# A change to a kernel

A Trainium2 kernel in raw Bass. Each change is traced through the code before it is run; then its result is given, and at the end why.

## The inputs

From the reference program:

~~~python
kernel_name = 'mk_conv_preact_d4_conv_nchw64_r2_196aa5'
~~~

The reference program's inputs, by name, type and shape:

~~~text
x: float32 [4, 32, 64, 64]
L0_conv_W: float32 [1, 1, 9216, 16]
L0_conv_pw: float32 [16, 32, 1, 1]
L0_conv_pb: float32 [16]
L0_conv_cw: float32 [16, 16, 3, 3]
L0_conv_cb: float32 [16]
L1_conv_weights: float32 [32, 32, 9]
L1_conv_tap_offsets: float32 [9, 2]
L2_conv_gk1: float32 [4, 16, 32, 4, 4]
L2_conv_gk2: float32 [4, 1, 16, 1, 1]
L2_conv_w1: float32 [4, 32, 32, 3, 3]
L2_conv_b1: float32 [4, 32]
L2_conv_gamma1: float32 [4, 32]
L2_conv_beta1: float32 [4, 32]
L2_conv_w2: float32 [4, 32, 32, 3, 3]
L2_conv_b2: float32 [4, 32]
L2_conv_gamma2: float32 [4, 32]
L2_conv_beta2: float32 [4, 32]
L3_conv_w1: float32 [10, 32, 32, 3, 3]
L3_conv_w2: float32 [10, 32, 32, 3, 3]
L3_conv_alpha: float32 [10]
L3_conv_bn1_gamma: float32 [32]
L3_conv_bn1_beta: float32 [32]
L3_conv_bn1_mean: float32 [32]
L3_conv_bn1_var: float32 [32]
L3_conv_bn2_gamma: float32 [32]
L3_conv_bn2_beta: float32 [32]
L3_conv_bn2_mean: float32 [32]
L3_conv_bn2_var: float32 [32]
~~~

## The kernel

This version passes the check below. Parts that the changes do not touch are left out, as marked.

~~~python
from contextlib import ExitStack
import concourse.bass as bass
from concourse import mybir
F32 = mybir.dt.float32
F32R = mybir.dt.float32r
I32 = mybir.dt.int32
ALU = mybir.AluOpType
ACT = mybir.ActivationFunctionType
AX = mybir.AxisListType
B, C, H, W = 4, 32, 64, 64
P = B * C
PIX = H * W
E0 = 16
NE = 4
NM = 10
TAPS = 9
PW = W + 2
PH = 68
CH = 512
# ... lines 20 to 33 stand in the diff
CP_ROWS = 7
QR = 16
QROWS = QR + 2
NIMG = PH * PW
NPIX = B * PIX
WIN = 3
FAR = H + 1
# ... lines 41 to 47 stand in the diff
PIECES = ((0, 8), (8, 11), (11, 19), (19, 27))
STACK_DMA = ((27, 43), (43, 59), (59, 67))
IMG_V = 40
# ... lines 51 to 54 left out
PB, CB, B1, G1, BE1, B2, G2, BE2 = 0, 1, 2, 3, 4, 5, 9, 13
N1G, N1B, N1M, N1V, N2G, N2B, N2M, N2V, AL, DY, DX = 17, 18, 19, 20, 21, 22, 23, 24, 25, 35, 44
NPAR = 53
def build(nc, x, w0, pw, cw, w1, w2a, w2b, w3a, w3b, par, out):
    ctx = ExitStack()
    with ctx:
        cursor = [nc.sbuf_base]
        def sb(name, shape, dt=F32, at=None):
            size = 4
            for n in shape[1:]:
                size *= n
            size = -(-size // 32) * 32
            if at is None:
                at = -(-cursor[0] // 32) * 32
                cursor[0] = at + size
            return nc.alloc_sbuf_tensor_at(name, shape, dt, offset=at), at, at + size
        def sem(name):
            return ctx.enter_context(nc.semaphore(name))
        X = sb("X", [P, PIX])[0]
        U, u_at, _ = sb("U", [P, PIX])
        IMG, img_at, _ = sb("IMG", [P, PH * PW])
        PAR = sb("PAR", [P, NPAR])[0]
# ... lines 77 to 81 left out
        MHALF = sb("MHALF", [P, C])[0]
# ... lines 83 to 94 left out
        SROW = sb("SROW", [P, C])[0]
# ... lines 96 to 99 left out
        SDIAG = sb("SDIAG", [P, C])[0]
        EMASK = sb("EMASK", [P, NE])[0]
# ... lines 102 to 127 stand in the diff
        W3 = sb("W3", [P, 2, TAPS, C])[0]
        SKF, skf_at, skf_end = sb("SK", [P, B * NIMG])
# ... lines 130 to 146 left out
        cursor[0] = skf_at
        RE = [sb(f"RE{i}", [P, B, CH])[0] for i in range(2)]
        cursor[0] = skf_end
# ... lines 150 to 153 left out
        assert cursor[0] <= hi_end, (cursor[0], hi_end)
        ps = [ctx.enter_context(nc.psum_tensor(f"ps{i}", [P, CH], F32)) for i in range(8)]
        x_in = [sem(f"x_in{i}") for i in range(4)]
# ... lines 157 to 162 stand in the diff
        w3_in_sbuf = sem("w3_in_sbuf")
        w3_mixed = sem("w3_mixed")
# ... lines 165 to 167 left out
        rstd_ready = sem("rstd_ready")
        coef_ready = sem("coef_ready")
# ... lines 170 to 186 stand in the diff
        sums_transposed = sem("sums_transposed")
        x1_done = sem("x1_done")
# ... lines 189 to 227 left out
        out_rows_done = sem("out_rows_done")
        x3_shifted = sem("x3_shifted")
# ... lines 230 to 236 stand in the diff
        far_strip = sem("far_strip")
        far_window = sem("far_window")
        far_conv = sem("far_conv")
        far_added = sem("far_added")
# ... lines 241 to 252 stand in the diff
            return HQ[32 * q:32 * q + 32, b0:b1, r * PW:(r + n) * PW].rearrange("p b (r c) -> p b r c", c=PW)[:, :, :, 1:1 + W]
        def half_rows(b, h):
            return HQ[:, b, (1 + h * CR) * PW:(1 + (h + 1) * CR) * PW].rearrange("p (r c) -> p r c", c=PW)[:, :, 1:1 + W]
# ... lines 256 to 262 left out
        def copy_rows(queue, part):
            r0, r1 = STACK_DMA[part]
            a, n = r0 * PW, (r1 - r0 - 1) * PW + W
            for b in range(B):
                for g in range(4):
                    queue.dma_start(SK[32 * g:32 * g + 32, b, a:a + n], IMG[32 * b:32 * b + 32, a + g:a + g + n]).then_inc(stack1_by_dma[part], 16)
        def relu_px(i):
            r0, r1 = RELU_ROWS[i]
# ... lines 271 to 276 stand in the diff
            for i in range(4):
                sp.dma_start(X[:, i * 1024:(i + 1) * 1024], x[:, i * 1024:(i + 1) * 1024]).then_inc(x_in[i], 16)
# ... lines 279 to 341 stand in the diff
            sp.wait_ge(image_by_vector, 2)
            copy_rows(sp, 1)
            for g in range(4):
                p = slice(32 * g, 32 * g + 32)
                sp.dma_start(W2A[p, :, :].rearrange("p (x d) n -> p x (d n)", x=3), w2a.rearrange("(x c) d n -> c x (d n)", x=3)).then_inc(w_l2, 16)
                sp.dma_start(W2B[p, :, :].rearrange("p (x d) o -> p x (d o)", x=3), w2b[:, g, :, :].rearrange("(x c) d o -> c x (d o)", x=3)).then_inc(w_l2, 16)
            for n in range(NCH):
                k = 2 * (n % 4) + 1 - n // 4
                sp.wait_ge(out_rows_done, n + 1)
                sp.dma_start(out[:, k * CH:(k + 1) * CH], OT[n % 4][:, :]).then_inc(out_written[n % 4], 16)
            for i in range(4):
                sp.wait_ge(out_written[i], 16 * NCH // 4)
        @block.gpsimd
        def _(gp):
            n = [0]
            def step(ins):
# ... lines 358 to 392 stand in the diff
            lim, flo, fra, within = (OFF[:, i, :] for i in range(4))
            step(gp.tensor_scalar(lim, off, float(-FAR), float(FAR), ALU.max, ALU.min))
# ... lines 395 to 454 left out
            for i, (g, be, m, v) in enumerate(((N1G, N1B, N1M, N1V), (N2G, N2B, N2M, N2V))):
# ... lines 456 to 459 left out
                step(gp.tensor_tensor(sh, PAR[:, m:m + 1], sc, ALU.mult))
                step(gp.tensor_tensor(sh, PAR[:, be:be + 1], sh, ALU.subtract))
# ... lines 462 to 468 stand in the diff
            rstd(2)
            gp.wait_ge(far_known, 1)
# ... lines 471 to 474 left out
            for m in (CP[:, :], HP[:, :, :], HQ[:, :, :]):
                gp.memset(m, 0.0).then_inc(zeroed, 1)
            rstd(3)
            gp.wait_ge(w3_in_sbuf, 4)
            gp.tensor_tensor(W3[:, 0, :, :], W3[:, 0, :, :], SROW[:, :].rearrange("p (a o) -> p a o", a=1).broadcast_to([P, TAPS, C]),
                             ALU.mult).then_inc(w3_mixed, 1)
            gp.wait_ge(bn_input_ready, 1)
            gp.tensor_tensor(Q2[:, 7, 1:2], Q2[:, 7, 0:1], MHALF[:, 0:1], ALU.pow).then_inc(bn_power_done, 1)
            gp.wait_ge(bn_input_ready, 4)
            gp.tensor_tensor(Q2[:, 4, :], Q2[:, 3, :], MHALF[:, 0:NE], ALU.pow).then_inc(bn_power_done, 1)
# ... lines 485 to 497 left out
            gp.tensor_tensor(EC[:, :, :, :], edge(U).rearrange("p (a r) c -> p a r c", a=1).broadcast_to([P, NE, H - 7, 2]),
                             Z[:, :, 6 * W:7 * W:W - 1].rearrange("p e (a c) -> p e a c", a=1).broadcast_to([P, NE, H - 7, 2]), ALU.add).then_inc(edge_cols_step, 1)
# ... lines 500 to 506 left out
            gp.tensor_tensor(edge(X), edge(X), EC[:, 0, :, :], ALU.add).then_inc(edge_cols_added, 1)
# ... lines 508 to 516 left out
            gp.tensor_tensor(X[:, 0:6 * W], X[:, 0:6 * W], T2[0][:, 0:6 * W], ALU.add).then_inc(edge_rows_added, 1)
            gp.tensor_tensor(X[:, (H - 1) * W:PIX], X[:, (H - 1) * W:PIX], T2[0][:, 6 * W:7 * W], ALU.add).then_inc(edge_rows_added, 1)
            rstd(4)
# ... lines 520 to 550 stand in the diff
            act.wait_ge(coef_ready, 1)
            for r0, r1 in ((26, 42), (10, 26)):
                norm(rows(IMG, 1 + r0, r1 - r0), r0, r1).then_inc(image_by_scalar, 1)
# ... lines 554 to 558 left out
            act.wait_ge(zeroed, Z_IMAGE)
# ... lines 560 to 563 left out
            act.wait_ge(zeroed, Z_LATER)
            act.activation(U[:, :], X[:, :], ACT.Identity, bias=NMR[:, 0:1], scale=RS[:, 0:1]).then_inc(norm2_done, 1)
            act.wait_ge(w3_summed, 1)
            for x in range(3):
                act.activation(W3[:, :, 3 * x:3 * x + 3, :], ps[4 + x][:, 0:6 * C].rearrange("p (i t o) -> p i t o", i=2, o=C), ACT.Copy).then_inc(w3_in_sbuf, 1)
            act.activation(SROW[:, :], ps[4][:, 6 * C:7 * C], ACT.Copy).then_inc(w3_in_sbuf, 1)
            act.wait_ge(bn1_ready, 1)
            for b in (1, 3):
                act.activation(hidden_rows(b, 1, 5), ps[b][:, 0:5 * W].rearrange("p (r c) -> p r c", c=W), ACT.Relu, bias=Q2[:, 7, 3:4],
                               scale=Q2[:, 7, 2:3]).then_inc(hidden_by_scalar, 1)
# ... lines 574 to 577 left out
            for i in range(N_RELU):
                _, m = relu_px(i)
# ... lines 580 to 587 left out
                elif 2 <= i < 2 + NE:
                    act.wait_ge(edge_rows_step, i - 1)
                    act.activation(T2[Z_ORDER[i - 2]][:, 0:7 * W], T2[Z_ORDER[i - 2]][:, 0:7 * W], ACT.Relu).then_inc(edge_rows_relu, 1)
            act.wait_ge(coef_ready, 3)
            norm(rows(IMG, 1 + IMG_V, H - IMG_V), IMG_V, H).then_inc(image_by_scalar, 1)
# ... lines 593 to 595 left out
            act.activation(X[:, :], X[:, :], ACT.Identity, bias=S3[:, 3:4]).then_inc(x3_shifted, 1)
            for h in range(2):
                act.wait_ge(conv3_done, h + 1)
                for b in range(2):
                    act.activation(half_rows(b, h), ps[4 * h + b][:, :].rearrange("p (r c) -> p r c", c=W), ACT.Relu,
                                   bias=S3[:, 1:2]).then_inc(hidden3_by_scalar, 1)
                act.wait_ge(hidden3_by_scalar, 2 * h + 2)
                for q in range(3):
                    if h == 0:
                        act.activation(quarter_rows(q, 0, 2, QR + 1, 1), quarter_rows(q + 1, 0, 2, 1, 1), ACT.Copy).then_inc(halo_by_scalar, 1)
                    else:
# ... lines 607 to 684 stand in the diff
                    for b in range(B):
                        ins = pe.matmul(ps[k % 4][32 * b:32 * b + 32, :], wt(y), rows(SK[:, b, :], k * CR + y, CR, 0),
                                        start=(y == 0), stop=(y == slots - 1))
                ins.then_inc(done, 1)
            def copy_piece(n):
# ... lines 690 to 693 left out
                for b in range(B):
                    p = slice(32 * b, 32 * b + 32)
# ... lines 696 to 702 stand in the diff
            pe.wait_ge(image_by_vector, 1)
            copy_piece(0)
# ... lines 705 to 771 left out
            for i in range(N_RELU):
                if i + 1 < N_RELU:
                    copy_experts(i + 1)
                _, m = relu_px(i)
# ... lines 776 to 815 left out
        def _(ve):
            n = [0]
            def step(ins):
                n[0] += 1
                ins.then_inc(vector_step, 1)
                ve.wait_ge(vector_step, n[0])
            def coefs(k):
                step(ve.bn_aggr(MV[:, :], ST[:, :, :]))
                ve.tensor_scalar(VE[:, :], MV[:, 1:2], EPS, None, ALU.add).then_inc(var_ready, 1)
                ve.wait_ge(rstd_ready, k)
# ... lines 826 to 828 left out
            for k in range(NCH):
                if k % 2 == 0:
                    ve.wait_ge(x_in[k // 2], 16)
                ins = ve.bn_stats(ST[:, k, :], X[:, k * CH:(k + 1) * CH])
            step(ins)
# ... lines 834 to 899 stand in the diff
                                        MV[p, 0:1], RS[p, 0:1], ALU.subtract, ALU.mult)
            coefs(2)
            norm(rows(IMG, 1, 10), 0, 10).then_inc(image_by_vector, 1)
            norm(rows(IMG, 43, H - 42), 42, H).then_inc(image_by_vector, 1)
# ... lines 904 to 910 left out
            def add2(k):
                ve.wait_ge(conv1_done, k + 1)
                xs = X[:, k * CH:(k + 1) * CH]
                ve.tensor_tensor(xs, ps[k % 4][:, :], xs, ALU.add).then_inc(x2_done, 1)
# ... lines 915 to 919 left out
            with ve.If(far > 0):
# ... lines 921 to 927 left out
                with ve.Fori(0, TAPS) as tap:
# ... lines 929 to 936 left out
                    with ve.Fori(0, NCH) as k:
# ... lines 938 to 943 left out
                        xs = X[:, bass.ds(k * CH, CH)]
# ... lines 945 to 1012 left out
            def relu_share(i):
                _, m = relu_px(i)
# ... lines 1015 to 1023 left out
            for i in range(N_RELU):
# ... lines 1025 to 1034 left out
                xs = inner(X[:, r0 * W:r1 * W], r1 - r0)
# ... lines 1036 to 1096 left out
    ins, args = {}, []
# ... lines 1098 to 1104 left out
~~~

## The check

Each version is built for the chip and then run in the instruction-level simulator with its race detector on. The run must end, and the outputs must be finite and agree with the reference within bounds. A version can fail by a data race, a semaphore race, a deadlock, NaN or inf, wrong values, a read of memory that it has not written, or a refusal by the build. The simulator fills memory that was never written with NaN and refuses most reads of bytes that still belong to an earlier tile. The race detector takes semaphore waits and drains, with what follows from them, as order. Queue order serves between TensorE's matmuls and transposes, except in the row-tile case below; on another engine it does not order a compute instruction's write after an earlier compute instruction's read, whatever the distance. It also counts as data races, when nothing orders them, two engines on one PSUM bank and 32-partition quadrant, reads included; two matmuls from different row tiles of one tiling mode into one bank and quadrant; and two Pool instructions in which different Q7 cores both read or both write the same 16 partitions, the cores being counted from each operand's start partition. A wait on an engine's compute instruction covers its earlier compute instructions. Most reads of SBUF or PSUM bytes last written under another tensor's name are refused, padding included.

## Change 1, to the kernel above

~~~diff
--- before.py
+++ after.py
@@ -20,14 +20,17 @@
 NCH = PIX // CH
 CR = CH // W
 EPS = 1e-5
-NT = H * PW // P
-STRIP_T = 5
-SL = STRIP_T * P
-S0 = SL + 2 * PW
+NT = PIX // P
+STRIP_T = 4
+SL = CR * W
+S0 = (CR // 2 + 1) * W
 TIT = 2 * STRIP_T
 STEPS = NT // TIT
-REST = NT - STEPS * TIT
-NDMA = 21
+NHI = 12
+NREST = 25
+NFIX = 6
+QP = 9
+PL = (H + 2) // 2 * W
 CROWS = 8
 REP = H - CROWS + 1
 HR = CROWS + 2
@@ -41,7 +44,7 @@
 FROWS = 2 * FAR + H + 1
 FCOLS = 2 * FAR + PW + 1
 Z_DIAG = 2
-Z_BORDER = Z_DIAG + 1 + 2 * 3 + 1
+Z_BORDER = Z_DIAG + 1 + 2 * 2 + 1
 Z_WEIGHT = Z_BORDER
 Z_IMAGE = Z_WEIGHT + 3
 Z_LATER = Z_IMAGE + 3
@@ -102,26 +105,27 @@
         ID = sb("ID", [P, P])[0]
         S3 = sb("S3", [P, 8])[0]
         top = cursor[0]
-        HI = sb("HI", [P, PH * PW], F32R)[0]
-        LO = sb("LO", [P, PH * PW], F32R)[0]
-        P1 = sb("P1", [P, PH * PW])[0]
-        HS = [sb(f"HS{i}", [P, B, S0], F32R)[0] for i in range(2)]
-        LS = [sb(f"LS{i}", [P, B, S0], F32R)[0] for i in range(2)]
-        TS = [sb("TS0", [96, B, SL], F32R, at=img_at)[0], sb("TS1", [96, B, SL], F32R, at=u_at)[0]]
+        HI = sb("HI", [P, 2, PL + 2], F32R)[0]
+        LO = sb("LO", [P, 2, PL + 2], F32R)[0]
+        HS = [sb(f"HS{i}", [P, B, 2, S0], F32R)[0] for i in range(2)]
+        LS = [sb(f"LS{i}", [P, B, 2, S0], F32R)[0] for i in range(2)]
+        TS = [sb("TS0", [96, B, 2, SL // 2], F32R, at=img_at)[0], sb("TS1", [96, B, 2, SL // 2], F32R)[0]]
         WA = sb("WA", [P, 3, CH], F32R)[0]
         WB = sb("WB", [P, 3, CH], F32R)[0]
         WC = sb("WC", [96, CH], F32R)[0]
-        PT, pt_at, _ = sb("PT", [P, 4 * CH + 64])
-        RA = sb("RA", [P, 3, CH], at=pt_at)[0]
-        PWB = sb("PWB", [P, 2, B, E0])[0]
-        CWB = sb("CWB", [P, 6, 2, B, E0])[0]
-        PARA, para_at, _ = sb("PARA", [B * E0, H * PW])
-        WR3, _, wr3_end = sb("WR3", [96, NM, 3 * C], at=para_at)
+        PT = sb("PT", [P, 2 * NCH, B, 2, E0])[0]
+        RA = sb("RA", [P, 3, CH])[0]
+        PWB = sb("PWB", [P, 3 * E0])[0]
+        CWB = sb("CWB", [P, 6, 2 * E0])[0]
+        PB8 = sb("PB8", [P, 1])[0]
+        PQ = sb("PQ", [P, B, QP * PW])[0]
+        PO, po_at, _ = sb("PO", [P, 4 * CH])
+        WR3, _, wr3_end = sb("WR3", [96, NM, 3 * C], at=po_at)
         WR3B = sb("WR3B", [96, NM, 3 * C], at=wr3_end)[0]
         PROD = [sb(f"PROD{i}", [P, CH])[0] for i in range(2)]
         RED = [sb(f"RED{i}", [P, P])[0] for i in range(2)]
         assert cursor[0] <= nc.sbuf_usable_end, (cursor[0], nc.sbuf_usable_end)
-        hi_end = cursor[0]
+        hi_end = nc.sbuf_usable_end
         cursor[0] = top
         W2A = sb("W2A", [P, TAPS, NE * C])[0]
         W2B = sb("W2B", [P, TAPS, C])[0]
@@ -157,6 +161,7 @@
         w_pw, w_cw, w_main, w_par, w_l1, w_l2, w_l3 = (sem(f"w_{n}") for n in ("pw", "cw", "main", "par", "l1", "l2", "l3"))
         zeroed = sem("zeroed")
         w0_split = sem("w0_split")
+        w0_moved = sem("w0_moved")
         w1_mixed = sem("w1_mixed")
         mix_ready = sem("mix_ready")
         w3_summed = sem("w3_summed")
@@ -170,17 +175,21 @@
         norm0_done = sem("norm0_done")
         hi_done = sem("hi_done")
         lo_done = sem("lo_done")
-        pw_conv_done = sem("pw_conv_done")
-        p1_lower_done = sem("p1_lower_done")
-        p1_upper_done = sem("p1_upper_done")
+        pw_edge_done = sem("pw_edge_done")
+        pq_by_vector = sem("pq_by_vector")
+        pq_by_scalar = sem("pq_by_scalar")
+        cw_copied = sem("cw_copied")
         para_conv_done = sem("para_conv_done")
-        para_even_done = sem("para_even_done")
-        para_odd_done = sem("para_odd_done")
-        para_pads = sem("para_pads")
+        para_by_vector = sem("para_by_vector")
+        para_by_scalar = sem("para_by_scalar")
         pt_done = sem("pt_done")
-        pt_in_sbuf = sem("pt_in_sbuf")
+        pt_by_vector = sem("pt_by_vector")
+        pt_by_scalar = sem("pt_by_scalar")
+        first_repeat = sem("first_repeat")
         strip_hi = [sem(f"strip_hi{i}") for i in range(2)]
-        strip_ready = [sem(f"strip_ready{i}") for i in range(2)]
+        strip_rest = [sem(f"strip_rest{i}") for i in range(2)]
+        strip_fixed = [sem(f"strip_fixed{i}") for i in range(2)]
+        first_fixed = sem("first_fixed")
         tile_done = sem("tile_done")
         product_done = sem("product_done")
         sum_done = sem("sum_done")
@@ -230,7 +239,6 @@
         out_written = [sem(f"out_written{i}") for i in range(4)]
         stats1_done = sem("stats1_done")
         averaged = sem("averaged")
-        block0_in_sbuf = sem("block0_in_sbuf")
         far_known = sem("far_known")
         far_image = sem("far_image")
         far_weights = sem("far_weights")
@@ -241,12 +249,16 @@
         far_over = sem("far_over")
         def rows(ap, r, n, c=1, w=W):
             return ap[:, r * PW:(r + n) * PW].rearrange("p (r c) -> p r c", c=PW)[:, :, c:c + w]
-        def para_rows(q, h):
-            return PARA[:, 16 * q * PW:16 * (q + 1) * PW].rearrange("p (r h c) -> p r h c", h=2, c=PW)[:, :, h, 0:W]
-        def pw_bank(k):
-            return ps[(6, 7, 0, 1)[k % 4]]
-        def pair_bank(pair):
-            return ps[4 + pair % 4][:, 0:2 * P]
+        def even_odd_rows(b, t, r, n):
+            return U[32 * b:32 * b + 32, :].rearrange("p (r t c) -> p r t c", t=2, c=W)[:, r:r + n, t, :]
+        def pq_rows(b, q, n):
+            return PQ[:, b, q * PW:(q + n) * PW].rearrange("p (r c) -> p r c", c=PW)[:, :, 1:1 + W]
+        def pq_bank(b):
+            return ps[b][:, :].rearrange("p (r c) -> p r c", c=W)
+        def pq_edge_bank(b):
+            return ps[4 + b][:, 0:W].rearrange("p (r c) -> p r c", c=W)
+        def sums_bank(half):
+            return ps[4 + half][:, :]
         def hidden_rows(b, r, n):
             return HP[:, b, r * PW:(r + n) * PW].rearrange("p (r c) -> p r c", c=PW)[:, :, 1:1 + W]
         def quarter_rows(q, b0, b1, r, n):
@@ -271,6 +283,33 @@
             return r0 * W, (r1 - r0) * W
         def copy_bank(i, b):
             return ps[COPY_BANKS[4 * i + b]]
+        def plane_rows(m, k, t):
+            a = 1 + (k * CR // 2 + 1 - t) * W
+            return m[:, t, a:a + CR // 2 * W].rearrange("p (r c) -> p r c", c=W)
+        def chunk_rows(k, t):
+            return U[:, k * CH:(k + 1) * CH].rearrange("p (r t c) -> p r t c", t=2, c=W)[:, :, 1 - t, :]
+        def stack_hi(queue, s, half, batches):
+            for b in batches:
+                for g in range(3):
+                    m = S0 - g // 2
+                    queue.dma_start(HS[half][32 * g:32 * g + 32, b, :, 0:m].bitcast(F32),
+                                    HI[32 * b:32 * b + 32, :, bass.ds(s * (SL // 2) + g, m)].bitcast(F32)).then_inc(strip_hi[half], 16)
+        def stack_lo(queue, s, half):
+            for b in range(B):
+                for g, stack in enumerate((HS, LS)):
+                    queue.dma_start(stack[half][96:128, b, :, :].bitcast(F32),
+                                    LO[32 * b:32 * b + 32, :, bass.ds(s * (SL // 2) + g, S0)].bitcast(F32)).then_inc(strip_rest[half], 16)
+        def stack_third(queue, s, half, batches):
+            m = SL // 2 - 1
+            for b in batches:
+                for dy in (0, 2):
+                    queue.dma_start(TS[half][32 * dy:32 * dy + 32, b, :, 0:m].bitcast(F32),
+                                    LO[32 * b:32 * b + 32, :, bass.ds(s * (SL // 2) + dy // 2 * W + 2, m)].bitcast(F32)).then_inc(strip_rest[half], 16)
+                for h in range(2):
+                    queue.dma_start(TS[half][32:64, b, h, 0:m].bitcast(F32),
+                                    LO[32 * b:32 * b + 32, 1 - h, bass.ds(s * (SL // 2) + h * W + 2, m)].bitcast(F32)).then_inc(strip_rest[half], 16)
+        def wrapped(m, p, c):
+            return m[p, :, :, :].rearrange("p b t (r c) -> p (b t r) c", c=W)[:, :, c:c + 1]
         block = ctx.enter_context(nc.Block())
         @block.sync
         def _(sp):
@@ -279,63 +318,36 @@
             sp.dma_start(PAR[:, :], par).then_inc(w_par, 16)
             sp.wait_ge(zeroed, Z_DIAG)
             for b in range(B):
-                sp.dma_start(PWB[32 * b:32 * b + 32, :, b, :], pw).then_inc(w_pw, 16)
-            for b in range(B):
-                lo, up = slice(16 * b, 16 * b + 16), slice(64 + 16 * b, 80 + 16 * b)
-                for p, slot, h, dy in ((lo, 0, 0, 0), (up, 0, 0, 1), (up, 0, 1, 0), (lo, 3, 0, 2), (lo, 3, 1, 1), (up, 3, 1, 2)):
-                    sp.dma_start(CWB[p, slot:slot + 3, h, b, :], cw[:, dy, :, :]).then_inc(w_cw, 16)
+                sp.dma_start(PWB[32 * b:32 * b + 32, E0:2 * E0], pw[:, 0, :]).then_inc(w_pw, 16)
+            low, high = slice(0, E0), slice(E0, 2 * E0)
+            for p, i, h, dy in ((low, 0, 0, 0), (high, 0, 0, 1), (high, 0, 1, 0), (low, 1, 0, 2), (low, 1, 1, 1), (high, 1, 1, 2)):
+                sp.dma_start(CWB[p, 3 * i:3 * i + 3, E0 * h:E0 * h + E0], cw[:, dy, :, :]).then_inc(w_cw, 16)
             for g in range(3):
                 sp.dma_start(RA[32 * g:32 * g + 32, :, :], w0[g:9:3, :, :].rearrange("t c n -> c t n")).then_inc(w_main, 16)
             sp.dma_start(RA[96:128, :, :], w0[0:9:3, :, :].rearrange("t c n -> c t n")).then_inc(w_main, 16)
-            def stack_hi(s, half, n):
-                m = n + 2 * PW
-                for b in range(B):
-                    for g in range(3):
-                        sp.dma_start(HS[half][32 * g:32 * g + 32, b, 0:m].bitcast(F32),
-                                     HI[32 * b:32 * b + 32, bass.ds(s * SL + g, m)].bitcast(F32)).then_inc(strip_hi[half], 16)
-            def stack_lo(s, half, n):
-                m = n + 2 * PW
-                for b in range(B):
-                    for g, stack in enumerate((HS, LS)):
-                        sp.dma_start(stack[half][96:128, b, 0:m].bitcast(F32),
-                                     LO[32 * b:32 * b + 32, bass.ds(s * SL + g, m)].bitcast(F32)).then_inc(strip_ready[half], 16)
-            def stack_third(s, half, n):
-                for b in range(B):
-                    for dy in range(3):
-                        sp.dma_start(TS[half][32 * dy:32 * dy + 32, b, 0:n].bitcast(F32),
-                                     LO[32 * b:32 * b + 32, bass.ds(s * SL + dy * PW + 2, n)].bitcast(F32)).then_inc(strip_ready[half], 16)
-            def repeat_hi(half, n, count):
-                m = n + 2 * PW
-                sp.wait_ge(strip_hi[half], 16 * 12 * count)
-                sp.dma_start(LS[half][0:96, :, 0:m].bitcast(F32), HS[half][0:96, :, 0:m].bitcast(F32)).then_inc(strip_ready[half], 16)
-            for half in range(2):
-                sp.wait_ge(hi_done, half + 2)
-                stack_hi(half, half, SL)
-                sp.wait_ge(lo_done, half + 2)
-                stack_lo(half, half, SL)
-                if half:
-                    sp.wait_ge(lo_done, NCH)
-                    sp.wait_ge(pw_conv_done, NCH)
-                stack_third(half, half, SL)
-                repeat_hi(half, SL, 1)
-            sp.wait_ge(pt_done, 5)
+            def repeat_hi(half, count):
+                sp.wait_ge(strip_hi[half], 16 * NHI * count)
+                sp.dma_start(LS[half][0:96, :, :, :].bitcast(F32), HS[half][0:96, :, :, :].bitcast(F32)).then_inc(strip_rest[half], 16)
+            sp.wait_ge(hi_done, 3)
+            stack_hi(sp, 0, 0, (0, 1))
+            sp.wait_ge(lo_done, 3)
+            stack_third(sp, 0, 0, range(B))
+            sp.wait_ge(hi_done, 5)
+            stack_hi(sp, 1, 1, range(B))
+            repeat_hi(1, 1)
+            sp.wait_ge(lo_done, 5)
+            stack_third(sp, 1, 1, (2, 3))
+            sp.wait_ge(pt_done, 4)
             sp.dma_start(WR3[:, :, :], w3a).then_inc(w_l3, 16)
             sp.dma_start(WR3B[:, :, :], w3b).then_inc(w_l3, 16)
             for g in range(4):
                 sp.dma_start(W1R[32 * g:32 * g + 32, :, :], w1).then_inc(w_l1, 16)
             with sp.Fori(1, STEPS) as it:
                 for half in range(2):
-                    s = 2 * it + half
                     sp.wait_ge(tile_done, (2 * it + half - 1) * B * STRIP_T)
-                    stack_hi(s, half, SL)
-                    stack_lo(s, half, SL)
-                    stack_third(s, half, SL)
-                    repeat_hi(half, SL, it + 1)
-            sp.wait_ge(tile_done, (2 * STEPS - 1) * B * STRIP_T)
-            stack_hi(2 * STEPS, 0, REST * P)
-            stack_lo(2 * STEPS, 0, REST * P)
-            stack_third(2 * STEPS, 0, REST * P)
-            repeat_hi(0, REST * P, STEPS + 1)
+                    stack_hi(sp, 2 * it + half, half, range(B))
+                    repeat_hi(half, it + 1)
+                    stack_third(sp, 2 * it + half, half, (2, 3))
             sp.wait_ge(zeroed, Z_IMAGE)
             sp.wait_ge(image_by_scalar, 1)
             copy_rows(sp, 0)
@@ -358,35 +370,56 @@
                 n[0] += 1
                 ins.then_inc(pool_step, 1)
                 gp.wait_ge(pool_step, n[0])
-            gp.memset(PWB[:, :, :, :], 0.0).then_inc(zeroed, 1)
-            gp.memset(CWB[:, :, :, :], 0.0).then_inc(zeroed, 1)
-            gp.memset(P1[:, :], 0.0).then_inc(zeroed, 1)
-            gp.memset(PARA[:, :].rearrange("p (r c) -> p r c", c=PW)[:, :, W:PW], 0.0).then_inc(para_pads, 1)
+            gp.memset(PWB[:, :], 0.0).then_inc(zeroed, 1)
+            gp.memset(CWB[:, :, :], 0.0).then_inc(zeroed, 1)
+            gp.memset(PQ[:, :, :], 0.0).then_inc(zeroed, 1)
             def clear_border(m):
                 gp.memset(m[:, 0:PW + 1].bitcast(F32), 0.0).then_inc(zeroed, 1)
                 gp.memset(m[:, PW + W + 1:(H + 1) * PW + W + 1].bitcast(F32).rearrange("p (r c) -> p r c", c=PW)[:, :, 0:PW - W], 0.0).then_inc(zeroed, 1)
                 gp.memset(m[:, (H + 1) * PW + 1:PH * PW].bitcast(F32), 0.0).then_inc(zeroed, 1)
-            clear_border(HI)
-            clear_border(LO)
+            for m in (HI, LO):
+                gp.memset(m[:, :, 0:1 + W].bitcast(F32), 0.0).then_inc(zeroed, 1)
+                gp.memset(m[:, :, 1 + PL - W:PL + 2].bitcast(F32), 0.0).then_inc(zeroed, 1)
             gp.memset(MHALF[:, :], -0.5).then_inc(zeroed, 1)
             step(gp.memset(ID[:, :], 0.0))
             step(gp.affine_select(out=ID[:, :], in_=ID[:, :], compare_op=ALU.not_equal, fill=1.0, base=0,
                                   pattern=[[-1, P]], channel_multiplier=1))
+            step(gp.memset(PB8[:, :], 0.0))
             gp.wait_ge(zeroed, Z_WEIGHT)
+            for half in range(2):
+                step(gp.memset(HS[half][64:96, :, :, S0 - 1:S0].bitcast(F32), 0.0))
+                step(gp.memset(TS[half][:, :, :, SL // 2 - 1:SL // 2].bitcast(F32), 0.0))
+            gp.wait_ge(w_par, 16)
+            step(gp.tensor_copy(PB8[0:112, :], PAR[0:112, PB:PB + 1]))
+            gp.wait_ge(w_cw, 16 * 6)
+            for g in range(1, 4):
+                gp.tensor_copy(CWB[32 * g:32 * g + 32, :, :], CWB[0:32, :, :]).then_inc(cw_copied, 1)
+                gp.wait_ge(cw_copied, g)
             def rstd(k):
                 gp.wait_ge(var_ready, k)
                 gp.tensor_tensor(RS[:, :], VE[:, :], MHALF[:, 0:1], ALU.pow).then_inc(rstd_ready, 1)
                 gp.wait_ge(rstd_ready, k)
             rstd(1)
-            for k in range(NCH):
-                gp.wait_ge(hi_done, k + 1)
-                gp.tensor_tensor(rows(LO, 1 + k * CR, CR), U[:, k * CH:(k + 1) * CH].rearrange("p (r c) -> p r c", c=W),
-                                 rows(HI, 1 + k * CR, CR).bitcast(F32), ALU.subtract).then_inc(lo_done, 1)
+            gp.wait_ge(norm0_done, NCH)
+            def lo(n):
+                k, t = n // 2, 1 - n % 2
+                gp.wait_ge(hi_done, n + 1)
+                gp.tensor_tensor(plane_rows(LO, k, t), chunk_rows(k, t), plane_rows(HI, k, t).bitcast(F32), ALU.subtract).then_inc(lo_done, 1)
+            for n_lo in range(3):
+                lo(n_lo)
+            gp.wait_ge(lo_done, 3)
+            gp.wait_ge(w0_split, 1)
+            gp.tensor_copy(WB[96:128, :, :], WA[32:64, :, :]).then_inc(w0_moved, 1)
+            gp.wait_ge(w0_moved, 1)
+            for dy in range(3):
+                gp.tensor_copy(WC[32 * dy:32 * dy + 32, :], WA[64:96, dy, :]).then_inc(w0_moved, 1)
+                gp.wait_ge(w0_moved, dy + 2)
+            for n_lo in range(3, 2 * NCH):
+                lo(n_lo)
             step(gp.memset(AVG[:, :, :], 0.0))
             for b in range(B):
                 step(gp.affine_select(out=AVG[:, :, :], in_=AVG[:, :, :], compare_op=ALU.not_equal, fill=1.0 / B,
                                       base=-32 * b, pattern=[[0, B], [-1, C]], channel_multiplier=1))
-            gp.wait_ge(w_par, 16)
             for g in range(4):
                 step(gp.memset(XG[32 * g:32 * g + 32, :], float(g)))
             off = PAR[:, DY:DY + 2 * TAPS]
@@ -462,7 +495,7 @@
             step(gp.tensor_scalar(S3[:, 4:5], S3[:, 3:4], -1.0, None, ALU.mult))
             step(gp.tensor_scalar(SDIAG[:, :], AVG[:, 0, :], S3[:, 0:1], None, ALU.mult))
             gp.memset(CT[:, :], 0.0).then_inc(mix_ready, 1)
-            gp.wait_ge(tile_done, 132)
+            gp.wait_ge(tile_done, B * NT)
             gp.wait_ge(x1_done, NCH)
             clear_border(IMG)
             gp.wait_ge(zeroed, Z_IMAGE)
@@ -520,31 +553,51 @@
         @block.scalar
         def _(act):
             act.wait_ge(zeroed, Z_BORDER)
-            def hi(k):
+            def hi(n):
+                k, t = n // 2, 1 - n % 2
                 act.wait_ge(norm0_done, k + 1)
-                act.activation(rows(HI, 1 + k * CR, CR), U[:, k * CH:(k + 1) * CH].rearrange("p (r c) -> p r c", c=W), ACT.Copy).then_inc(hi_done, 1)
-            hi(0)
-            hi(1)
+                act.activation(plane_rows(HI, k, t), chunk_rows(k, t), ACT.Copy).then_inc(hi_done, 1)
+            act.activation(SROW[:, 0:1], MHALF[:, 0:1], ACT.Relu)
+            for n in range(3):
+                hi(n)
+            act.wait_ge(hi_done, 3)
+            stack_hi(act, 0, 0, (2, 3))
             act.wait_ge(w_par, 16)
-            for k in range(NCH):
-                act.wait_ge(pw_conv_done, k + 1)
-                act.activation(rows(P1[0:64, :], 1 + k * CR, CR), pw_bank(k)[0:64, :].rearrange("p (r c) -> p r c", c=W), ACT.Relu,
-                               bias=PAR[0:64, PB:PB + 1]).then_inc(p1_lower_done, 1)
-                if k + 2 < NCH:
-                    hi(k + 2)
-            for q in range(4):
-                act.wait_ge(para_conv_done, q + 1)
-                act.activation(para_rows(q, 0), ps[4 + q % 2][0:64, :].rearrange("p (r c) -> p r c", c=W), ACT.Identity,
-                               bias=PAR[0:64, CB:CB + 1]).then_inc(para_even_done, 1)
-            with act.Fori(0, STEPS) as it:
-                for pair in range(STRIP_T):
-                    act.wait_ge(sums_transposed, it * TIT + 2 * pair + 2)
-                    act.activation(P1[:, bass.ds(it * 2 * SL + pair * 2 * P, 2 * P)], pair_bank(pair), ACT.Copy).then_inc(block0_in_sbuf, 1)
-            for pair in range(2):
-                g = STEPS * TIT + 2 * pair
-                n = min(2, NT - g)
-                act.wait_ge(sums_transposed, g + n)
-                act.activation(P1[:, g * P:(g + n) * P], pair_bank(pair)[:, 0:n * P], ACT.Copy).then_inc(block0_in_sbuf, 1)
+            act.wait_ge(rstd_ready, 1)
+            act.wait_ge(pw_edge_done, 1)
+            for b in range(2):
+                act.activation(pq_rows(b, 0, 8), pq_bank(b), ACT.Relu, bias=PAR[:, PB:PB + 1]).then_inc(pq_by_scalar, 1)
+            for b in range(2):
+                act.activation(pq_rows(b, 8, 1), pq_edge_bank(b), ACT.Relu, bias=PB8[:, 0:1]).then_inc(pq_by_scalar, 1)
+            act.wait_ge(pq_by_scalar, 2)
+            for b in range(2):
+                act.activation(PQ[0:E0, b, 1:1 + W], PQ[0:E0, b, 1:1 + W], ACT.Copy, scale=0.0).then_inc(pq_by_scalar, 1)
+            act.wait_ge(lo_done, 3)
+            stack_lo(act, 0, 0)
+            for j in (0, 2):
+                act.wait_ge(para_conv_done, j + 1)
+                act.activation(PO[:, j * CH:(j + 1) * CH], ps[j][:, :], ACT.Identity, bias=PAR[:, CB:CB + 1]).then_inc(para_by_scalar, 1)
+            for j in (1, 3):
+                act.wait_ge(pt_done, j + 1)
+                act.activation(PT[:, 4 * j:4 * j + 4, :, :, :].rearrange("p u b h e -> p (u b h e)"), ps[4 + j][:, :], ACT.Copy).then_inc(pt_by_scalar, 1)
+            for n in range(3, 2 * NCH):
+                hi(n)
+            def fix(half, count, rest):
+                act.wait_ge(strip_hi[half], 16 * NHI * count)
+                act.wait_ge(strip_rest[half], rest)
+                for m, p, c in ((HS, slice(0, 32), 0), (HS, slice(64, 96), W - 1), (HS, slice(96, 128), 0),
+                                (LS, slice(0, 32), 0), (LS, slice(64, 96), W - 1), (TS, slice(0, 96), W - 1)):
+                    act.activation(wrapped(m[half], p, c), wrapped(m[half], p, c).bitcast(F32), ACT.Copy, scale=0.0).then_inc(strip_fixed[half], 1)
+            act.wait_ge(lo_done, 5)
+            stack_lo(act, 1, 1)
+            stack_third(act, 1, 1, (0, 1))
+            fix(1, 1, 16 * NREST)
+            with act.Fori(1, STEPS) as it:
+                for half in range(2):
+                    act.wait_ge(tile_done, (2 * it + half - 1) * B * STRIP_T)
+                    stack_lo(act, 2 * it + half, half)
+                    stack_third(act, 2 * it + half, half, (0, 1))
+                    fix(half, it + 1, 16 * NREST * it + (16 * (NREST - 1) if half == 0 else 16 * NREST))
             def norm(out_ap, k0, k1, p=slice(0, P), c0=0, c1=W):
                 return act.activation(out_ap, X[p, k0 * W:k1 * W].rearrange("p (r c) -> p r c", c=W)[:, :, c0:c1], ACT.Identity,
                                       bias=NMR[p, 0:1], scale=RS[p, 0:1])
@@ -607,78 +660,94 @@
                         act.activation(quarter_rows(q + 1, 0, 2, 0, 1), quarter_rows(q, 0, 2, QR, 1), ACT.Copy).then_inc(halo_by_scalar, 1)
         @block.tensor
         def _(pe):
+            def fill_x(n):
+                for _ in range(n):
+                    pe.matmul(ps[7][:, W:W + 256], X[:, 0:P], X[:, 0:256], start=True, stop=True)
+            pe.wait_ge(x_in[0], 16)
+            fill_x(12)
             pe.wait_ge(w_pw, 64)
-            for k in range(NCH):
-                pe.wait_ge(norm0_done, k + 1)
-                if k >= 4:
-                    pe.wait_ge(p1_lower_done, k - 3)
-                    pe.wait_ge(p1_upper_done, k - 3)
-                pe.matmul(pw_bank(k)[:, :], PWB[:, :, :, :], U[:, k * CH:(k + 1) * CH], start=True, stop=True).then_inc(pw_conv_done, 1)
-            pe.wait_ge(w_cw, 16 * 6 * B)
-            for q in range(4):
-                pe.wait_ge(p1_lower_done, min(2 * q + 3, NCH))
-                pe.wait_ge(p1_upper_done, min(2 * q + 3, NCH))
-                if q >= 2:
-                    pe.wait_ge(para_even_done, q - 1)
-                    pe.wait_ge(para_odd_done, q - 1)
-                for i in range(6):
-                    a = (16 * q + i // 3 * 2) * PW
-                    ins = pe.matmul(ps[4 + q % 2][:, :], CWB[:, i, :, :, :],
-                                    P1[:, a:a + 16 * PW].rearrange("p (r h c) -> p r h c", h=2, c=PW)[:, :, 0, i % 3:i % 3 + W],
-                                    start=(i == 0), stop=(i == 5))
-                ins.then_inc(para_conv_done, 1)
-            pe.wait_ge(para_pads, 1)
-            for q in range(5):
-                pe.wait_ge(para_even_done, min(q + 1, 4))
-                pe.wait_ge(para_odd_done, min(q + 1, 4))
-                if q >= 2:
-                    pe.wait_ge(pt_in_sbuf, q - 1)
-                for t in range(8 if q < 4 else 1):
-                    a = (8 * q + t) * P
-                    ins = pe.transpose(ps[6 + q % 2][:, t * 64:(t + 1) * 64], PARA[:, a:a + P], ID[0:64, 0:64])
+            for j in range(4):
+                pe.wait_ge(norm0_done, min(2 * j + 3, NCH))
+                q0 = 1 if j == 0 else 0
+                o = slice(32 * j, 32 * j + 32)
+                for b in range(B):
+                    pe.matmul(ps[b][o, :], PWB[32 * b:32 * b + 32, 0:32], even_odd_rows(b, 0, 8 * j, 8), start=True, stop=False)
+                for b in range(B):
+                    pe.matmul(ps[b][o, q0 * W:CH], PWB[32 * b:32 * b + 32, 16:48], even_odd_rows(b, 1, 8 * j - 1 + q0, 8 - q0), start=False, stop=True)
+                for b in range(B):
+                    ins = pe.matmul(ps[4 + b][o, 0:W], PWB[32 * b:32 * b + 32, 16:48], even_odd_rows(b, 1, 8 * j + 7, 1), start=True, stop=(j == 3))
+                if j < 3:
+                    for b in range(B):
+                        pe.matmul(ps[4 + b][o, 0:W], PWB[32 * b:32 * b + 32, 0:32], even_odd_rows(b, 0, 8 * j + 8, 1), start=False, stop=True)
+            ins.then_inc(pw_edge_done, 1)
+            pe.wait_ge(pq_by_vector, 1)
+            fill_x(3)
+            pe.wait_ge(cw_copied, 3)
+            pe.wait_ge(w_cw, 16 * 6)
+            pe.wait_ge(pq_by_scalar, 6)
+            pe.wait_ge(pq_by_vector, 6)
+            for t in range(6):
+                a, dx = t // 3 * PW, t % 3
+                for b in range(B):
+                    for j in range(4):
+                        p = slice(32 * j, 32 * j + 32)
+                        ins = pe.matmul(ps[j][32 * b:32 * b + 32, :], CWB[p, t, :],
+                                        PQ[p, b, a:a + 8 * PW].rearrange("p (r c) -> p r c", c=PW)[:, :, dx:dx + W], start=(t == 0), stop=(t == 5))
+                        if t == 5 and b == B - 1:
+                            ins.then_inc(para_conv_done, 1)
+            fill_x(2)
+            for j in range(4):
+                if j % 2 == 0:
+                    pe.wait_ge(para_by_scalar, j // 2 + 1)
+                else:
+                    pe.wait_ge(para_by_vector, j // 2 + 1)
+                for u in range(4):
+                    a = j * CH + u * P
+                    ins = pe.transpose(ps[4 + j][:, u * P:(u + 1) * P], PO[:, a:a + P], ID[:, :])
                 ins.then_inc(pt_done, 1)
             def tile(half, t, b):
-                px = lambda s, off, k=P: s[half][0:k, b, off + t * P:off + (t + 1) * P]
+                r = t // 2 * 4 + t % 2
+                def px(s, dy):
+                    a = (r + dy) // 2 * W
+                    return s[half][:, b, (r + dy) % 2, a:a + P]
                 for dy in range(3):
-                    pe.matmul(ps[b][:, :], px(HS, dy * PW), WA[:, dy, :], start=(dy == 0), stop=False)
-                    pe.matmul(ps[b][:, :], px(LS, dy * PW), WB[:, dy, :], start=False, stop=False)
-                pe.matmul(ps[b][:, :], px(TS, 0, 96), WC[:, :], start=False, stop=True).then_inc(tile_done, 1)
-            def back(j, g, it=0):
+                    pe.matmul(ps[b][:, :], px(HS, dy), WA[:, dy, :], start=(dy == 0), stop=False)
+                    pe.matmul(ps[b][:, :], px(LS, dy), WB[:, dy, :], start=False, stop=False)
+                pe.matmul(ps[b][:, :], px(TS, 0), WC[:, :], start=False, stop=True).then_inc(tile_done, 1)
+            def back(j, g, chunk=None):
                 pe.wait_ge(sum_done, 4 * g + 4)
-                first = isinstance(it, int) and it == 0
-                if j == 8:
-                    pe.wait_ge(block0_in_sbuf, STRIP_T * it + 1)
-                elif j == 0 and not first:
-                    pe.wait_ge(block0_in_sbuf, STRIP_T * it)
-                elif j % 2 == 0 and not first:
-                    pe.wait_ge(block0_in_sbuf, STRIP_T * (it - 1) + j // 2 + 1)
-                pe.transpose(pair_bank(j // 2)[:, j % 2 * P:(j % 2 + 1) * P], RED[j % 2][:, :], ID[:, :]).then_inc(sums_transposed, 1)
-            def block0(it, tiles, first=False):
-                for j in range(tiles):
+                if chunk is not None:
+                    pe.wait_ge(x1_done, chunk - 1)
+                r = j % STRIP_T // 2 * 4 + j % 2
+                pe.transpose(sums_bank(j // STRIP_T).rearrange("p (r c) -> p r c", c=W)[:, r:r + 3:2, :], RED[j % 2][:, :], ID[:, :]).then_inc(sums_transposed, 1)
+            def block0(it, first=False):
+                for j in range(TIT):
                     half, t = j // STRIP_T, j % STRIP_T
                     g = it * TIT + j
-                    if t == 0:
-                        pe.wait_ge(strip_ready[half], 16 * NDMA * (it + 1))
+                    if t == 0 and half == 0 and first:
+                        pe.wait_ge(first_fixed, 4)
+                        pe.wait_ge(first_repeat, 1)
+                    elif t == 0:
+                        pe.wait_ge(strip_fixed[half], NFIX * (it + half))
                     for b in range(B):
                         if not (first and j == 0):
                             pe.wait_ge(product_done, 4 * g + b - 3)
                         tile(half, t, b)
                     if j > 0:
-                        back(j - 1, g - 1, it)
+                        back(j - 1, g - 1, 2 * it + (j - 1) // STRIP_T if (j - 1) % STRIP_T == 0 and not first else None)
                     elif not first:
                         back(TIT - 1, g - 1)
             def fill(n, bank=7):
                 for _ in range(n):
                     pe.matmul(ps[bank][:, 0:2 * P], ONE[:, :], REPL[:, :, :].rearrange("p (a b) c -> p a (b c)", a=1).broadcast_to([P, 2, P]), start=True, stop=True)
-            pe.wait_ge(w0_split, 4)
-            block0(0, TIT, True)
+            pe.wait_ge(w0_split, 2)
+            pe.wait_ge(w0_moved, 4)
+            block0(0, True)
             with pe.Fori(1, STEPS) as it:
-                block0(it, TIT)
-            block0(STEPS, REST)
-            pe.wait_ge(block0_in_sbuf, STEPS * STRIP_T)
+                block0(it)
             pe.wait_ge(mix_ready, 1)
             fill(4)
-            back(REST - 1, NT - 1, STEPS)
+            back(TIT - 1, NT - 1)
             fill(10)
             def conv(k, wt, slots, done):
                 for y in range(slots):
@@ -696,7 +765,7 @@
                     for g in range(4):
                         ins = pe.matmul(ps[4 + b][32 * g:32 * g + 32, 0:(r1 - r0) * W], REPL[p, 0, :], image_piece(b, r0, r1, g), start=True, stop=True)
                 ins.then_inc(stack_copied, 1)
-            pe.wait_ge(block0_in_sbuf, STEPS * STRIP_T + 2)
+            pe.wait_ge(x1_done, NCH)
             pe.wait_ge(mix_ready, 1)
             pe.wait_ge(w1_mixed, 1)
             pe.wait_ge(zeroed, Z_IMAGE)
@@ -834,66 +903,71 @@
             coefs(1)
             for k in range(NCH):
                 ve.tensor_scalar(U[:, k * CH:(k + 1) * CH], X[:, k * CH:(k + 1) * CH], MV[:, 0:1], RS[:, 0:1], ALU.subtract, ALU.mult).then_inc(norm0_done, 1)
-            ve.wait_ge(w_par, 16)
-            for k in range(NCH):
-                ve.wait_ge(pw_conv_done, k + 1)
-                ve.tensor_scalar(rows(P1[64:128, :], k * CR, CR), pw_bank(k)[64:128, :].rearrange("p (r c) -> p r c", c=W),
-                                 PAR[64:128, PB:PB + 1], 0.0, ALU.add, ALU.max).then_inc(p1_upper_done, 1)
             ve.wait_ge(w_main, 64)
             ve.tensor_copy(WA[:, :, :], RA[:, :, :]).then_inc(w0_split, 1)
+            ve.wait_ge(w_par, 16)
+            ve.wait_ge(pw_edge_done, 1)
+            for b in (3, 2):
+                ve.tensor_scalar(pq_rows(b, 8, 1), pq_edge_bank(b), PB8[:, 0:1], 0.0, ALU.add, ALU.max).then_inc(pq_by_vector, 1)
+            for b in (2, 3):
+                ve.tensor_scalar(pq_rows(b, 0, 8), pq_bank(b), PAR[:, PB:PB + 1], 0.0, ALU.add, ALU.max).then_inc(pq_by_vector, 1)
+            ve.wait_ge(pq_by_vector, 4)
+            for b in (2, 3):
+                ve.memset(PQ[0:E0, b, 1:1 + W], 0.0).then_inc(pq_by_vector, 1)
+            ve.wait_ge(strip_hi[0], 16 * NHI)
+            ve.memset(wrapped(HS[0], slice(0, 32), 0).bitcast(F32), 0.0).then_inc(first_fixed, 1)
+            ve.memset(wrapped(HS[0], slice(64, 96), W - 1).bitcast(F32), 0.0).then_inc(first_fixed, 1)
+            ve.wait_ge(first_fixed, 2)
+            ve.tensor_copy(LS[0][0:96, :, :, :], HS[0][0:96, :, :, :]).then_inc(first_repeat, 1)
             ve.wait_ge(w0_split, 1)
             ve.tensor_tensor(WB[0:96, :, :], RA[0:96, :, :], WA[0:96, :, :].bitcast(F32), ALU.subtract).then_inc(w0_split, 1)
-            ve.tensor_copy(WB[96:128, :, :], WA[32:64, :, :]).then_inc(w0_split, 1)
-            for dy in range(3):
-                ins = ve.tensor_copy(WC[32 * dy:32 * dy + 32, :], WA[64:96, dy, :])
-            ins.then_inc(w0_split, 1)
-            ve.wait_ge(w0_split, 4)
-            for q in range(4):
-                ve.wait_ge(para_conv_done, q + 1)
-                ve.tensor_scalar(para_rows(q, 1), ps[4 + q % 2][64:128, :].rearrange("p (r c) -> p r c", c=W),
-                                 PAR[64:128, CB:CB + 1], None, ALU.add).then_inc(para_odd_done, 1)
-            for q in range(5):
-                ve.wait_ge(pt_done, q + 1)
-                n_pt = CH if q < 4 else 64
-                ve.tensor_copy(PT[:, q * CH:q * CH + n_pt], ps[6 + q % 2][:, 0:n_pt]).then_inc(pt_in_sbuf, 1)
-            ve.wait_ge(pt_in_sbuf, 5)
+            for j in (1, 3):
+                ve.wait_ge(para_conv_done, j + 1)
+                ve.tensor_scalar(PO[:, j * CH:(j + 1) * CH], ps[j][:, :], PAR[:, CB:CB + 1], None, ALU.add).then_inc(para_by_vector, 1)
+            for j in (0, 2):
+                ve.wait_ge(pt_done, j + 1)
+                ve.tensor_copy(PT[:, 4 * j:4 * j + 4, :, :, :].rearrange("p u b h e -> p (u b h e)"), ps[4 + j][:, :]).then_inc(pt_by_vector, 1)
+            ve.wait_ge(strip_rest[0], 16 * (NREST - 1))
+            ve.memset(wrapped(HS[0], slice(96, 128), 0).bitcast(F32), 0.0).then_inc(first_fixed, 1)
+            ve.memset(wrapped(TS[0], slice(0, 96), W - 1).bitcast(F32), 0.0).then_inc(first_fixed, 1)
+            ve.wait_ge(pt_by_vector, 2)
+            ve.wait_ge(pt_by_scalar, 2)
             def reduce(j, b, m):
                 ve.wait_ge(product_done, m + 1)
                 ve.tensor_reduce(RED[j % 2][:, 32 * b:32 * b + 32], PROD[b % 2][:, :].rearrange("p (o e) -> p o e", e=E0), AX.X, ALU.add).then_inc(sum_done, 1)
-            def finish_chunk(k):
-                ve.wait_ge(block0_in_sbuf, 2 * k + 3)
-                xs = X[:, bass.ds(k * CH, CH)].rearrange("p (r c) -> p r c", c=W)
-                d = P1[:, bass.ds(k * (CR * PW), CR * PW)].rearrange("p (r c) -> p r c", c=PW)[:, :, 0:W]
-                ve.tensor_tensor(xs, d, xs, ALU.add).then_inc(x1_done, 1)
+            def finish_chunk(k, half):
+                ve.wait_ge(sums_transposed, STRIP_T * k + STRIP_T)
+                xs = X[:, bass.ds(k * CH, CH)]
+                ve.tensor_tensor(xs, sums_bank(half), xs, ALU.add).then_inc(x1_done, 1)
                 ve.wait_ge(x1_done, k + 1)
                 ve.bn_stats(ST[:, bass.ds(k, 1), :], xs).then_inc(stats1_done, 1)
-            def product(b, g):
-                m = 4 * g + b
+            def product(j, b, slot, m):
                 ve.wait_ge(tile_done, m + 1)
                 if not isinstance(m, int) or m >= 2:
                     ve.wait_ge(sum_done, m - 1)
-                para = PT[:, bass.ds(g * (B * E0) + b * E0, E0)]
+                para = PT[:, bass.ds(slot, 1), b, j % 2, :]
                 ve.tensor_tensor(PROD[b % 2][:, :].rearrange("p (o e) -> p o e", e=E0), ps[b][:, :].rearrange("p (o e) -> p o e", e=E0),
-                                 para.rearrange("p (a e) -> p a e", a=1).broadcast_to([P, C, E0]), ALU.mult).then_inc(product_done, 1)
-            def block0(it, tiles, finish, first=False):
-                for j in range(tiles):
+                                 para.broadcast_to([P, C, E0]), ALU.mult).then_inc(product_done, 1)
+            def block0(it, first=False):
+                for j in range(TIT):
                     g = it * TIT + j
                     for b in range(B):
-                        product(b, g)
+                        product(j, b, it * STRIP_T + j // 2, 4 * g + b)
                         if b > 0:
                             if b == 1 and not (first and j < 2):
                                 ve.wait_ge(sums_transposed, g - 1)
                             reduce(j, b - 1, 4 * g + b - 1)
                         elif not (first and j == 0):
                             reduce((j - 1) % 2, 3, 4 * g - 1)
-                    if j in finish:
-                        finish_chunk(finish[j])
-            block0(0, TIT, {8: 0}, True)
+                    if j == 1 and not first:
+                        finish_chunk(2 * it - 1, 1)
+                    elif j == 5:
+                        finish_chunk(2 * it, 0)
+            block0(0, True)
             with ve.Fori(1, STEPS) as it:
-                block0(it, TIT, {3: 2 * it - 1, 8: 2 * it})
-            block0(STEPS, REST, {0: 2 * STEPS - 1, 1: 2 * STEPS})
-            reduce(REST - 1, 3, 4 * NT - 1)
-            finish_chunk(NCH - 1)
+                block0(it)
+            reduce(TIT - 1, 3, 4 * NT - 1)
+            finish_chunk(NCH - 1, 1)
             ve.wait_ge(stats1_done, NCH)
             def norm(out_ap, k0, k1, p=slice(0, P), c0=0, c1=W):
                 return ve.tensor_scalar(out_ap, X[p, k0 * W:k1 * W].rearrange("p (r c) -> p r c", c=W)[:, :, c0:c1],
~~~

### Trace

1. Hunks in order.
 - Constants: NT=32, STRIP_T=4, SL=512, S0=320, TIT=8, STEPS=4, PL=2112, NHI=12, NREST=25, NFIX=6, Z_BORDER=8.
 - SBUF: HI/LO become two row-parity planes, HS/LS/TS are reshaped, P1 and PARA go, PQ, PO and PB8 come, WR3 sits on PO.
 - Semaphores: w0_moved, pq_*, cw_copied, para_by_*, pt_by_*, first_*, strip_rest and strip_fixed are new.
 - Helpers: plane_rows, chunk_rows, stack_*, wrapped.
 - SP: shorter preload, Fori(1,4) with hi, repeat and half of the third stack.
 - Pool: plane borders, PB8, CWB copies, 16 lo steps, weight moves.
 - Scalar: 16 hi steps, PQ/PO/PT shares, DMA issue, fixes.
 - TensorE: pointwise and parallel convs on banks 0-7, tiles, sums in banks 4/5.
 - VectorE: the matching shares, first-strip fixes, finish_chunk from PSUM.

2. Space. The top region is HI+LO 33856, HS+LS 40960, TS1 8192, WA+WB 12288, WC 2048, PT 8192, RA 6144, PWB+CWB+PB8 992, PQ 9504, PO 8192, PROD+RED 5120: about 135.5 kB, against about 151 kB before. WR3 and WR3B take 7680 of PO's 8192. SP issues them after `sp.wait_ge(pt_done, 4)`, so PO's transposes have read it.

3. Zero counts. PWB, CWB, PQ, two each for HI and LO, and MHALF give 8 = Z_BORDER. Padded row R sits at plane R%2, q=R//2. plane_rows gives t=1: q=4k..4k+3; t=0: q=4k+1..4k+4. The top pad (t=0,q=0) and bottom pad (t=1,q=32) are cleared; in HI the other cleared rows are overwritten by hi after `act.wait_ge(zeroed, Z_BORDER)`. The largest DMA end is 7*256+2+319=2113, inside 2114.

4. Pointwise conv. Row tile b writes only banks b and 4+b, so no two row tiles share a bank. Does fill_x(3), writing bank 7, meet a reader? VectorE reads bank 7 first, for b=3, and `pe.wait_ge(pq_by_vector, 1)` covers it. The counts are 6 and 6 on pq_by_scalar and pq_by_vector. In the parallel conv row tile j writes bank j only; the banks' readers are covered by both waits for 6. PQ's last read ends at 66+528=594, its size. PB8 is written before rstd(1), which both readers wait on through rstd_ready.

5. Strip counts. Per strip: hi 4*3=12; lo 8, third 4*4=16, repeat 1, so 25. The first strip of half 0 has VectorE's copy instead: 24. The loop's rest value for half 0, it=1, is 400+384=784=16*(24+25). Half 1 gives 800. PE waits strip_fixed[0]>=6 at it=1 and strip_fixed[1]>=6 at it=0; both fit. HS column 319 of partitions 64-95 is set by Pool before rstd(1) and by VectorE after rstd_ready, hence ordered.

6. Sums. back at chunk c waits x1_done >= c-1, i.e. chunk c-2 has left the bank. At it=1, j=1: x1_done>=1, supplied by finish_chunk(0) at j=5 of the first trip. At j=5: x1_done>=2, supplied at VectorE's j=1, which itself needs sums_transposed 8, given by PE at j=0. No cycle here.

7. Which hi/lo steps does each strip read? Step n covers k=n//2, t=1-n%2. Strip 0 reads q=0..4: n=0,1,2, so count 3, and both waits are for 3. Strip 1 reads up to q=8 on plane 1, n=4, so count 5, which is waited too. Strip 2 reads indices 512 to 832, q up to 12: plane 0 needs n=5 and plane 1 needs n=6, so count 7. Strip 7 needs n=15.

8. Who waits for more than 5? On SP the last are `sp.wait_ge(hi_done, 5)` and `sp.wait_ge(lo_done, 5)`. The loop has only `sp.wait_ge(tile_done, (2 * it + half - 1) * B * STRIP_T)`, 16 for strip 2. On Scalar `act.wait_ge(lo_done, 5)` is the last, and `stack_lo(act, 2 * it + half, half)` follows a tile_done wait alone.

9. Might tile_done carry the order? For tile_done 16 PE needs first_fixed 4, first_repeat, w0_split 2, w0_moved 4 and product_done up to 12. w0_moved is incremented by Pool before `for n_lo in range(3, 2 * NCH)`. The first_fixed chain rests on strip 0's DMAs (lo_done 3). The products need pt_by_vector and pt_by_scalar, and Scalar gives pt_by_scalar before `for n in range(3, 2 * NCH): hi(n)`. So HI steps 5 and 6 are not before SP's stack_hi of strip 2, and LO steps 5 and 6 are before no DMA of strip 2.

10. Do later strips gain the order? tile_done 32 includes strip_fixed[1]>=6, which Scalar increments after hi(15), so HI is ordered from strip 3 on. LO is not: Pool's lo(5) to lo(15) increment only lo_done, and no product, sum or x1_done depends on them. Strip 3 on LO needs n=8; nothing supplies it. Waiting on a Pool compute instruction covers Pool's earlier compute instructions, not later ones. The removed block held `sp.wait_ge(lo_done, NCH)`, with NCH then all the LO steps; that wait has no counterpart.

11. Does the issuing queue close it? The Trainium skill's page on DMA gives a completion semaphore as the order an author has, and the engines run their own streams. Pool's LO writes and the DMAs' LO reads share bytes: for strip 2, plane 0 q=9..12 written by lo(5). In practice Pool may be well ahead by time, so the values would come out right, but the detector takes only waits and drains.

12. Remaining places. wrapped merges b, t and r with one stride (320=5*64, 256=4*64), legal. PT slot it*4+j//2 with half j%2 matches tile rows 4*(j//2)+j%2 and two further. CWB copies are waited by cw_copied 3. No build fault or deadlock shows in the printed lines.

13. Weighing: the counts, space and banks hold. The certain fault is the missing order between `lo(n)` for n>=5 (with hi(5), hi(6) for strip 2) and the loop's strip DMAs reading LO and HI. It stands on every schedule as a happens-before gap. The forecast is a data race on HI or LO when strip 2 is stacked.

Verdict before the run: it fails with a data race (chance of passing: 14 in 100).

### Result

The version failed with a data race.

~~~text
RaceCondition: Single-core race (core 0)
READ(LO_81) without proper synchronization with prior op WRITE(LO_81) which is Pool instruction #35, but this READ is only synchronized with Pool instructions through #34. The current op is SDMA packets on HWDGE queue of Activation (qActDynamicHW) engines 0,1,2,3,4,5,6,7,8,9,10,11,12,13,14,15 (#30 on engine 0).
Prior Instruction I-609 :  PL TensorTensor wait:S[hi_done]>=6 out=[dt.float32r@LO_81_set+577:[[4228, 128], [1, 256]]] in=[dt.float32@U_50_set+1088:[[4096, 128], [128, 4], [1, 64]], dt.float32@HI_80_set+577:[[4228, 128], [1, 256]]] op=AluOpType.subtract  update:S[lo_done]++1
Current Instruction I-1172 : ACT DMACopy out=[dt.float32@HS0_82_set+245760:[[2560, 32], [320, 2], [1, 320]]] in=[dt.float32@LO_81_set:R[Activation_tmp_1170][[4228, 32], [2114, 2], [1, 320]]] queue=qActDynamicHW mode=Copy oob_is_err=True cce_op=AluOpType.bypass single_packet=False ant_dge_precooked=False  update:S[strip_rest0]+=16
~~~

## Trying a fix

Steps 8 to 10 found this. Pool #35 is `lo(5)`: `S[hi_done]>=6`, LO offset 577. I-1172 is the loop's `stack_lo` on Scalar, ordered only through #34, `lo(4)`, by `act.wait_ge(lo_done, 5)`. SP's loop has the same gap on HI and LO.

~~~diff
--- before.py
+++ after.py
@@ -343,4 +343,5 @@
             for g in range(4):
                 sp.dma_start(W1R[32 * g:32 * g + 32, :, :], w1).then_inc(w_l1, 16)
+            sp.wait_ge(lo_done, 2 * NCH)
             with sp.Fori(1, STEPS) as it:
                 for half in range(2):
@@ -593,4 +594,5 @@
             stack_third(act, 1, 1, (0, 1))
             fix(1, 1, 16 * NREST)
+            act.wait_ge(lo_done, 2 * NCH)
             with act.Fori(1, STEPS) as it:
                 for half in range(2):
~~~

Both issuing queues now wait for all 16 LO steps before strip 2. Each `lo(n)` waits for `hi_done` n+1, so the HI writes are covered too. Scalar has issued every `hi(n)` by then and Pool's steps need nothing from the loops, so no deadlock follows. No increment or space total changes. The remaining risk is a second fault in the loop or in left-out lines, which the race stopped the run from reaching. Chance of passing: 71 in 100.

The patched version passed the check.

The pass confirms that waiting for all 16 LO steps ends the reported race; the patched version was not run on a chip. The patch cures the fault and keeps both queues and the row planes. SP's line and Scalar's were not tested apart. It orders more than strip 2 needs: that strip reads only the first seven steps, yet its DMAs now wait for the last. The trace shows no other place to mend.

## Why change 1 failed

The check decides the case: a DMA read issued from another engine's queue needs an order back to the write, from semaphore waits or drains and what follows from them. Before the change SP issued every stack DMA, and all those of strip 2 and later came after `sp.wait_ge(lo_done, NCH)`, then every LO step; each LO step had waited for its `hi_done`. On a chip too, the Trainium skill's overview says, engines synchronize only through semaphores, so a late Pool could leave stale LO bytes in the stack.

The trace in hindsight. The forecast before the first run was right, and steps 7 to 10 decided it. Step 8's "only" passes over `repeat_hi`, which in SP's loop also waits on `strip_hi`; that wait counts stack DMAs and brings in none of the missing HI or LO steps. Step 11's remark that Pool "may be well ahead by time" is a guess that no run shows. The failure reports only an LO pair; the HI gap of strip 2 on SP was not reported. The pass of the patched version also shows, for the checker, no fault of space, banks or deadlock (steps 2, 4 and 6).

To carry over. When waits for all producer steps are cut to the steps that the first strips need, check for each issuing queue that the reads of the later strips are still ordered after the producer steps they need, by a wait before or in the loop or by a chain of other waits or drains.
